# A change to a kernel

A Trainium2 kernel in Tile for eight cores. Each change is traced through the code before it is run; then its result is given, and at the end why.

## The inputs

From the reference program:

~~~python
kernel_name = 'mk_seq_preln_d1_jaxref_r4_d73c2d'
_drawn_inputs = setup_float32
def setup_float32(seed: int=0):
    np.random.seed(seed)
    _w = jnp.asarray
    def _L0_attn_setup():
        import jax, jax.numpy as jnp
        import numpy as np
        D_MODEL = 256
        NUM_HEADS = 16
        B, S = (1, 1024)
        key = jax.random.key(0)
        kx, kq, kk, kv, ko = jax.random.split(key, 5)
        std = (1.0 / D_MODEL) ** 0.5
        def trunc(k):
            return std * jax.random.truncated_normal(k, -3.0, 3.0, (D_MODEL, D_MODEL), dtype=jnp.float32)
        return {'x': jax.random.normal(kx, (B, S, D_MODEL), dtype=jnp.float32), 'W_Q': trunc(kq), 'W_K': trunc(kk), 'W_V': trunc(kv), 'W_O': trunc(ko)}
    _L0_attn_in = _L0_attn_setup()
    def _L0_ffn_setup():
        import jax, jax.numpy as jnp
        import numpy as np
        HIDDEN = 256
        MOE_FF = 128
        SHARED_FF = 704
        NUM_EXPERTS = 16
        TOP_K = 2
        NORM_TOPK = True
        key = jax.random.key(0)
        ks = jax.random.split(key, 8)
        s = 0.02
        return {'layer_input': jax.random.normal(ks[0], (1, 512, HIDDEN), dtype=jnp.float32), 'gate_w': jax.random.normal(ks[1], (NUM_EXPERTS, HIDDEN), dtype=jnp.float32) * s, 'w_gate_up': jax.random.normal(ks[2], (NUM_EXPERTS, HIDDEN, 2 * MOE_FF), dtype=jnp.float32) * s, 'w_down': jax.random.normal(ks[3], (NUM_EXPERTS, MOE_FF, HIDDEN), dtype=jnp.float32) * s, 'shared_w_gate': jax.random.normal(ks[4], (SHARED_FF, HIDDEN), dtype=jnp.float32) * s, 'shared_w_up': jax.random.normal(ks[5], (SHARED_FF, HIDDEN), dtype=jnp.float32) * s, 'shared_w_down': jax.random.normal(ks[6], (HIDDEN, SHARED_FF), dtype=jnp.float32) * s, 'shared_gate_w': jax.random.normal(ks[7], (1, HIDDEN), dtype=jnp.float32) * s}
    _L0_ffn_in = _L0_ffn_setup()
    _d = {'L0_attn_x': _L0_attn_in['x'], 'L0_attn_W_Q': _L0_attn_in['W_Q'], 'L0_attn_W_K': _L0_attn_in['W_K'], 'L0_attn_W_V': _L0_attn_in['W_V'], 'L0_attn_W_O': _L0_attn_in['W_O'], 'L0_ffn_gate_w': _L0_ffn_in['gate_w'], 'L0_ffn_w_gate_up': _L0_ffn_in['w_gate_up'], 'L0_ffn_w_down': _L0_ffn_in['w_down'], 'L0_ffn_shared_w_gate': _L0_ffn_in['shared_w_gate'], 'L0_ffn_shared_w_up': _L0_ffn_in['shared_w_up'], 'L0_ffn_shared_w_down': _L0_ffn_in['shared_w_down'], 'L0_ffn_shared_gate_w': _L0_ffn_in['shared_gate_w']}
    _x0 = _d['L0_attn_x']
    _d['L0_attn_x'] = jax.random.normal(jax.random.fold_in(jax.random.key(0), 1), (8, 512, 256), dtype=_x0.dtype)
    del _x0
    return _d
def setup_float32(seed=0):
    import zlib
    import numpy as np
    out = dict(_drawn_inputs(seed))
    spreads = {}
    factors = {'L0_ffn_gate_w': 7.261,
     'L0_ffn_w_gate_up': 6.734,
     'L0_ffn_w_down': 6.73,
     'L0_ffn_shared_w_gate': 4.117,
     'L0_ffn_shared_w_up': 4.06,
     'L0_ffn_shared_w_down': 4.078,
     'L0_ffn_shared_gate_w': 8.0}
    for name, (base, spread) in spreads.items():
        noise = np.random.default_rng([zlib.crc32(name.encode()), seed]).standard_normal(out[name].shape)
        drawn = base * np.exp(spread * noise) if base else spread * noise
        out[name] = jnp.asarray(drawn.astype(out[name].dtype))
    for name, factor in factors.items():
        out[name] = (out[name] * factor).astype(out[name].dtype)
    return out
def setup_inputs():
    return {k: jnp.asarray(v).astype(jnp.bfloat16) for k, v in setup_float32(0).items()}
~~~

## The kernel

This version passes the check below.

~~~python
from contextlib import ExitStack
import concourse.bass as bass
import concourse.tile as tile
from concourse import mybir
from concourse.masks import make_identity
BF = mybir.dt.bfloat16
HF = mybir.dt.float16
F32 = mybir.dt.float32
ALU = mybir.AluOpType
ACT = mybir.ActivationFunctionType
P = 128
S = 512
D = 256
NT = 4
H = 16
E = 16
FF = 704
FB = 6
EPS = 1e-5
DEN_MIN = 1e-20
DEN_MAX = 1e30
BIG = 3.0e38
SILU_FROM = 2
GUARD = 128
FLAG = (0, 16, 0, 0)
def input_shard_spec():
    return {"L0_attn_x": (("core_a", "core_b", "hbm"), None, None)}
class Kernel:
    def __init__(self, tc, ins, outs, ctx):
        self.tc, self.nc, self.ins, self.out = tc, tc.nc, ins, outs[0]
        self.kept = {}
        self.late = []
        self.redo = False
        self.pool = ctx.enter_context(tc.tile_pool(name="main", bufs=1))
        self.wk = ctx.enter_context(tc.tile_pool(name="work", bufs=2))
        self.dram = ctx.enter_context(tc.tile_pool(name="dram", bufs=1, space=bass.MemoryType.DRAM))
        self.ps = ctx.enter_context(tc.tile_pool(name="ps", bufs=1, space=bass.MemoryType.PSUM))
    def sb(self, shape, dt, name):
        if name not in self.kept:
            self.kept[name] = self.pool.tile(shape, dt, name=name)
        return self.kept[name]
    def gu(self, shape, dt):
        return self.ps.tile(shape, dt, name="gu", bufs=2)
    def one(self, shape, dt):
        return self.ps.tile(shape, dt, name="acc", bufs=1)
    def sc(self, shape, dt):
        return self.ps.tile(shape, dt, name="sc", bufs=4)
    def load(self):
        nc, ins, sb = self.nc, self.ins, self.sb
        self.wkT = sb([P, 2, H, 32], BF, "wkT")
        self.wqT = sb([P, 2, H, 32], BF, "wqT")
        nc.vector.memset(self.wkT[:], 0.0)
        nc.vector.memset(self.wqT[:], 0.0)
        self.x = sb([P, NT, D], BF, "x")
        x = ins["L0_attn_x"][0].rearrange("(i p) d -> p i d", p=P)
        nc.sync.dma_start(out=self.x[:, 0:1], in_=x[:, 0:1])
        self.wraw = {}
        for k, eng in (("K", nc.scalar), ("Q", nc.sync), ("V", nc.sync), ("O", nc.sync)):
            if k == "V":
                nc.sync.dma_start(out=self.x[:, 1:], in_=x[:, 1:])
            t = sb([P, 2, D], BF, "w" + k)
            eng.dma_start(out=t[:], in_=ins["L0_attn_W_" + k].rearrange("(t p) d -> p t d", p=P))
            self.wraw[k] = t
        self.gw = sb([32, D], BF, "gw")
        nc.vector.memset(self.gw[:], 0.0)
        nc.sync.dma_start(out=self.gw[0:E, :], in_=ins["L0_ffn_gate_w"][:, :])
        nc.sync.dma_start(out=self.gw[E : E + 1, :], in_=ins["L0_ffn_shared_gate_w"][:, :])
        self.sgT = sb([P, 2, FB * P], BF, "sgT")
        self.suT = sb([P, 2, FB * P], BF, "suT")
        for t, k in ((self.sgT, "L0_ffn_shared_w_gate"), (self.suT, "L0_ffn_shared_w_up")):
            for dk in range(2):
                nc.sync.dma_start_transpose(out=t[:, dk, 0:FF], in_=ins[k][:, dk * P : (dk + 1) * P])
        self.sdr = sb([P, 2, FF], BF, "sdr")
        nc.sync.dma_start(out=self.sdr[:], in_=ins["L0_ffn_shared_w_down"].rearrange("(t p) f -> p t f", p=P))
        self.wgu = sb([P, E, 2, 256], BF, "wgu")
        self.wdn = sb([P, E, D], BF, "wdn")
        for q in range(4):
            for e in range(4 * q, 4 * q + 4, 2):
                nc.sync.dma_start(
                    out=self.wgu[:, e : e + 2],
                    in_=ins["L0_ffn_w_gate_up"][e : e + 2].rearrange("e (k p) f -> p e k f", p=P),
                )
            nc.sync.dma_start(
                out=self.wdn[:, 4 * q : 4 * q + 4],
                in_=ins["L0_ffn_w_down"][4 * q : 4 * q + 4].rearrange("e f d -> f e d"),
            )
    def warm(self, n):
        nc = self.nc
        if not hasattr(self, "z"):
            self.z = self.sb([P, 256], BF, "warm")
            nc.vector.memset(self.z[:], 0.0)
        pm = self.ps.tile([P, D], F32, name="acc", bufs=1)
        for _ in range(n):
            nc.tensor.matmul(pm[:], lhsT=self.z[:, 0:P], rhs=self.z[:], start=True, stop=True)
    def constants(self):
        nc, sb = self.nc, self.sb
        self.ident = sb([P, P], BF, "ident")
        make_identity(nc, self.ident[:])
        self.idh = sb([P, P], HF, "idh")
        nc.vector.tensor_copy(self.idh[:], self.ident[:])
        nc.vector.memset(sb([P, 1], BF, "one")[:], 1.0)
        self.mhalf = sb([P, NT], F32, "mhalf")
        nc.vector.memset(self.mhalf[:], -0.5)
        self.eps = sb([P, NT], F32, "eps")
        nc.vector.memset(self.eps[:], EPS)
        self.wvT = sb([P, 2, D], BF, "wvT")
        self.woT = sb([P, 2, D], BF, "woT")
        self.qT = [sb([P, 4, P], HF, f"qT{t}") for t in range(NT)]
        self.kT = [sb([P, 4, P], HF, f"kT{t}") for t in range(NT)]
        self.stat = [None] * NT
        self.xn = sb([P, NT, D], HF, "xn")
    def more_constants(self):
        nc, sb = self.nc, self.sb
        self.vaug = sb([P, NT, H, 17], HF, "vaug")
        self.causal = sb([P, P], BF, "causal")
        nc.gpsimd.memset(self.causal[:], 1.0)
        nc.gpsimd.affine_select(
            out=self.causal[:], in_=self.causal[:], pattern=[[1, P]],
            compare_op=ALU.is_ge, fill=0.0, base=0, channel_multiplier=-1,
        )
        nc.gpsimd.memset(self.vaug[:, :, :, 16:17], 1.0)
        nc.gpsimd.memset(sb([P, D + FLAG[1]], BF, "ob_1")[:], 0.0)
        self.sdT = sb([P, FB, D], BF, "sdT")
        for t in (self.sgT, self.suT):
            nc.gpsimd.memset(t[:, :, FF:], 0.0)
        nc.gpsimd.memset(self.sdT[64:P, FB - 1, :], 0.0)
        self.rep = [sb([P, 8], F32, f"rep{p}") for p in range(NT)]
        for p in range(NT):
            nc.gpsimd.memset(self.rep[p][:], BIG)
    def stats(self, x, n, tag):
        nc = self.nc
        st = self.wk.tile([P, n, 6], F32, name=tag + "st")
        mv = self.wk.tile([P, n, 2], F32, name=tag + "mv")
        rs = self.wk.tile([P, n], F32, name=tag + "rs")
        for i in range(n):
            nc.vector.bn_stats(out=st[:, i, :], in_=x[:, i, :])
        for i in range(n):
            nc.vector.bn_aggr(out=mv[:, i, :], in_=st[:, i, :])
        nc.gpsimd.tensor_tensor(out=rs[:], in0=mv[:, :, 1], in1=self.eps[:, 0:n], op=ALU.add)
        nc.gpsimd.tensor_tensor(out=rs[:], in0=rs[:], in1=self.mhalf[:, 0:n], op=ALU.pow)
        return mv, rs
    def transposes(self, pt, pieces, ident=None):
        ident = ident or self.ident
        for i, src in pieces:
            r, c = src.shape
            self.nc.tensor.transpose(pt[0:c, i, 0:r], src, ident[0:r, 0:r])
    def ln1(self, lo, hi):
        mv, rs = self.stats(self.x[:, lo:hi], hi - lo, f"ln1{lo}")
        for i in range(lo, hi):
            self.stat[i] = (mv[:, i - lo, 0:1], rs[:, i - lo : i - lo + 1])
    def norm1(self, t):
        self.nc.vector.tensor_scalar(
            out=self.xn[:, t, :], in0=self.x[:, t, :], scalar1=self.stat[t][0], scalar2=self.stat[t][1],
            op0=ALU.subtract, op1=ALU.mult,
        )
    def qkv_weights(self, k, alloc):
        nc, w = self.nc, self.wraw[k]
        pt = alloc([P, 8, P], BF)
        self.transposes(pt, [(2 * dk + o, w[:, o, dk * P : (dk + 1) * P]) for dk in range(2) for o in range(2)])
        yield
        if k in "QK":
            dst = self.wqT if k == "Q" else self.wkT
            for dk in range(2):
                (nc.vector.tensor_copy if k == "Q" else nc.scalar.copy)(
                    dst[:, dk, :, 0:16], pt[:, 2 * dk : 2 * dk + 2, :].rearrange("p t (h e) -> p (t h) e", e=16)
                )
        else:
            dst = self.wvT if k == "V" else self.woT
            copy = nc.scalar.copy
            copy(dst[:].rearrange("p a b -> p (a b)"), pt[:, 0:4, :].rearrange("p a b -> p (a b)"))
        yield
    def qkv(self, t):
        nc, xn = self.nc, self.xn
        pt = (self.one if t == 1 else self.sc)([P, 8, P], HF)
        self.transposes(pt, [(dk, xn[:, t, dk * P : (dk + 1) * P]) for dk in range(2)], self.idh)
        yield
        xnT = self.wk.tile([P, 2, P], HF, name="xnT", bufs=4)
        (nc.scalar.copy if t >= 2 else nc.vector.tensor_copy)(xnT[:], pt[:, 0:2, :])
        yield
        for wT, dst in ((self.wkT, self.kT), (self.wqT, self.qT)):
            pm = self.sc([P, 4, P], F32)
            for g in range(4):
                for dk in range(2):
                    nc.tensor.matmul(
                        pm[:, g, :], lhsT=wT[:, dk, 4 * g : 4 * g + 4, :].rearrange("p h e -> p (h e)"),
                        rhs=xnT[:, dk, :], start=dk == 0, stop=dk == 1,
                    )
            if dst is self.qT or t == 1:
                nc.scalar.copy(dst[t][:], pm[:])
            else:
                nc.vector.tensor_copy(dst[t][:], pm[:])
        pm = (self.sc if t else self.gu)([P, S], F32)
        for dk in range(2):
            nc.tensor.matmul(
                pm[:, 0:D], lhsT=xnT[:, dk, :], rhs=self.wvT[:, dk, :], start=dk == 0, stop=dk == 1,
            )
        nc.scalar.copy(self.vaug[:, t, :, 0:16], pm[:, 0:D].rearrange("p (h e) -> p h e", e=16))
        yield
    def gate_weights(self):
        nc = self.nc
        self.gwT = self.sb([P, 2, 32], BF, "gwT")
        pt = self.gu([P, 8, P], BF)
        self.transposes(pt, [(dk, self.gw[:, dk * P : (dk + 1) * P]) for dk in range(2)])
        yield
        nc.vector.tensor_copy(self.gwT[:], pt[:, 0:2, 0:32])
        yield
    def down_weights(self, f0):
        nc = self.nc
        pt = (self.sc if f0 else self.gu)([P, 8, P], BF)
        self.transposes(
            pt,
            [
                ((f - f0) * 2 + t, self.sdr[:, t, f * P : f * P + (P if f < 5 else 64)])
                for f in range(f0, f0 + 3) for t in range(2)
            ],
        )
        yield
        n = 3 if f0 == 0 else 2
        nc.vector.tensor_copy(
            self.sdT[:, f0 : f0 + n, :].rearrange("p f d -> p (f d)"),
            pt[:, 0 : 2 * n, :].rearrange("p a b -> p (a b)"),
        )
        if f0:
            nc.vector.tensor_copy(self.sdT[0:64, 5, :], pt[0:64, 4:6, :].rearrange("p a b -> p (a b)"))
        yield
    GS = (4, 2, 1, 1)
    def scores(self, p, m):
        nc = self.nc
        nb, gs = p + 1, self.GS[p]
        scs = [self.sc([P, gs, nb, P], F32) for _ in range(4)]
        for gi in range(gs):
            for kt in range(nb):
                for j in range(4):
                    r = slice(32 * j, 32 * j + 32)
                    nc.tensor.matmul(
                        scs[j][:, gi, kt, :], lhsT=self.kT[kt][r, m * gs + gi, :], rhs=self.qT[p][r, m * gs + gi, :],
                        start=True, stop=True,
                    )
        self.pr[p, m] = self.wk.tile([P, 4, gs, nb, P], BF, name="pr", bufs=3)
        self.scs = scs
    def exps(self, p, m, js):
        nc, pr, gs = self.nc, self.pr[p, m], self.GS[p]
        for j in js:
            nc.scalar.activation(out=pr[:, j], in_=self.scs[j][:], func=ACT.Exp, scale=0.25)
            if p == 0 and not self.redo:
                nc.vector.tensor_tensor(
                    out=pr[:, j, :, p, :], in0=pr[:, j, :, p, :],
                    in1=self.causal[:].unsqueeze(1).to_broadcast([P, gs, P]), op=ALU.mult,
                )
    def mask(self, p, m, j):
        pr = self.pr[p, m]
        self.nc.gpsimd.affine_select(
            out=pr[:, j : j + 2, :, p, :], in_=pr[:, j : j + 2, :, p, :], pattern=[[0, 2], [0, self.GS[p]], [1, P]],
            compare_op=ALU.is_ge, fill=0.0, base=0, channel_multiplier=-1,
        )
    def new_py(self, p):
        bank = self.ps.tile([P, S], F32, name="py", bufs=1)
        self.py[p] = bank[:, 0 : H * 17].rearrange("p (h e) -> p h e", e=17)
        self.rest[p] = bank[:, H * 17 :]
    def values(self, p, m):
        nc = self.nc
        nb, gs = p + 1, self.GS[p]
        if m == 0 and p < 2:
            self.new_py(p)
        py = self.py[p]
        pr = self.pr[p, m]
        for j in range(4):
            for gi in range(gs):
                h = 4 * (m * gs + gi) + j
                for kt in range(nb):
                    nc.tensor.matmul(
                        py[:, h, :], lhsT=pr[:, j, gi, kt, :], rhs=self.vaug[:, kt, h, :],
                        start=m == 0 and j == 0 and gi == 0 and kt == 0, stop=kt == nb - 1, skip_group_check=True,
                    )
    def safe(self, p, py):
        nc = self.nc
        ok = self.wk.tile([P, H], F32, name="ok")
        nc.vector.tensor_scalar(out=ok[:], in0=py[:, :, 16], scalar1=DEN_MAX, scalar2=None, op0=ALU.is_le)
        nc.vector.scalar_tensor_tensor(
            out=self.sb([P, NT, H], BF, "flags")[:, p, :], in0=py[:, :, 16], scalar=DEN_MIN, in1=ok[:],
            op0=ALU.is_ge, op1=ALU.mult,
        )
    def count_safe(self, every):
        nc = self.nc
        pf = self.sc([1, 8], F32)
        nc.tensor.matmul(pf[:], lhsT=self.sb([P, 1], BF, "one")[:], rhs=every[:, :, D], start=True, stop=True)
        yield
        self.count = self.sb([1, 1], mybir.dt.int32, "count")
        nc.vector.tensor_reduce(out=self.count[:], in_=pf[:], axis=mybir.AxisListType.X, op=ALU.min)
        yield
    def subtract_max(self):
        nc, wk = self.nc, self.wk
        kb = self.sb([P, 4], F32, "kb")
        kc = self.sb([P, 1], F32, "kc")
        nc.gpsimd.memset(kb[:], 0.0)
        nc.gpsimd.affine_select(
            out=kb[:], in_=kb[:], pattern=[[-32, 4]], compare_op=ALU.not_equal, fill=64.0, base=-16,
            channel_multiplier=1,
        )
        nc.vector.tensor_reduce(out=kc[:], in_=kb[:], axis=mybir.AxisListType.X, op=ALU.add)
        fut = self.sb([P, P], F32, "future")
        nc.gpsimd.memset(fut[:], 0.0)
        nc.gpsimd.affine_select(
            out=fut[:], in_=fut[:], pattern=[[-1, P]], compare_op=ALU.is_ge, fill=-BIG, base=0, channel_multiplier=1,
        )
        for p in range(NT):
            nb = p + 1
            mm = wk.tile([P, 4, 4, 32], HF, name="mm")
            nc.vector.memset(mm[:], 0.0)
            for g in range(4):
                for j in range(4):
                    r = slice(32 * j, 32 * j + 32)
                    sc = self.sc([P, nb, P], F32)
                    for kt in range(nb):
                        nc.tensor.matmul(
                            sc[:, kt, :], lhsT=self.qT[p][r, g, :], rhs=self.kT[kt][r, g, :], start=True, stop=True
                        )
                    dg = wk.tile([P, P], F32, name="dg")
                    mx = wk.tile([P, 2], F32, name="mx")
                    nc.vector.tensor_tensor(out=dg[:], in0=sc[:, p, :], in1=fut[:], op=ALU.add)
                    nc.vector.tensor_reduce(out=mx[:, 0:1], in_=dg[:], axis=mybir.AxisListType.X, op=ALU.max)
                    if p:
                        nc.vector.tensor_reduce(
                            out=mx[:, 1:2], in_=sc[:, 0:p, :], axis=mybir.AxisListType.XY, op=ALU.max
                        )
                        nc.vector.tensor_tensor(out=mx[:, 0:1], in0=mx[:, 0:1], in1=mx[:, 1:2], op=ALU.max)
                    nc.vector.tensor_scalar(
                        out=mm[:, g, j, 16:17], in0=mx[:, 0:1], scalar1=-1.0 / 64, scalar2=None, op0=ALU.mult
                    )
            pt = self.sc([P, 4, P], HF)
            self.transposes(
                pt, [(g, mm[:, g].rearrange("p a b -> p (a b)")) for g in range(4)], self.idh
            )
            nc.vector.tensor_tensor(out=self.qT[p][:], in0=self.qT[p][:], in1=pt[:], op=ALU.add)
        for t in range(NT):
            nc.vector.tensor_scalar(
                out=self.kT[t][:], in0=self.kT[t][:], scalar1=kc[:], scalar2=None, op0=ALU.add
            )
    def once_more(self, send, store):
        self.redo, inc = True, 0
        self.subtract_max()
        for p in range(NT):
            for m in range(4 // self.GS[p]):
                self.scores(p, m)
                self.exps(p, m, range(4))
                self.mask(p, m, 0)
                self.mask(p, m, 2)
                self.values(p, m)
            for _ in self.chain(p):
                pass
            for u in range(len(self.UNITS)):
                self.gate(p, u)
                self.up(p, u)
                self.flush()
                self.down(p, u, 0)
                self.down(p, u, 1)
            inc += send(p)
        store(inc)
        self.redo = False
    def chain(self, p):
        nc, wk = self.nc, self.wk
        py = self.py[p]
        alloc = self.one if p == 0 else self.sc
        rd = wk.tile([P, H], F32, name="rd")
        nc.vector.reciprocal(out=rd[:], in_=py[:, :, 16])
        yn = wk.tile([P, H, 16], HF, name="yn")
        nc.vector.tensor_tensor(
            out=yn[:], in0=py[:, :, 0:16], in1=rd[:].unsqueeze(2).to_broadcast([P, H, 16]), op=ALU.mult
        )
        if not self.redo and p < NT - 1:
            self.safe(p, py)
        if p in (1, 2):
            self.new_py(p + 1)
        yield
        def small(n, dt):
            if p not in (1, 2):
                return alloc([P, n], dt)[:]
            rest = self.rest[p + 1]
            return rest[:, 0:n] if dt == F32 else rest[:, 0 : n // 2].bitcast(dt)
        yf = yn[:].rearrange("p h e -> p (h e)")
        pt = small(2 * P, HF).rearrange("p (a b) -> p a b", b=P)
        self.transposes(pt, [(dk, yf[:, dk * P : (dk + 1) * P]) for dk in range(2)], self.idh)
        yield
        yT = wk.tile([P, 2, P], HF, name="yT")
        nc.vector.tensor_copy(yT[:], pt)
        yield
        po = alloc([P, D], F32)
        for g in range(2):
            nc.tensor.matmul(po[:], lhsT=yT[:, g, :], rhs=self.woT[:, g, :], start=g == 0, stop=g == 1)
        yield
        x1 = self.sb([P, 1, D], F32, f"x1_{p}")
        nc.vector.tensor_tensor(out=x1[:, 0, :], in0=po[:], in1=self.x[:, p, :], op=ALU.add)
        mv, rs = self.stats(x1, 1, "ln2")
        yield
        xh = wk.tile([P, D], HF, name="xh")
        nc.vector.tensor_scalar(
            out=xh[:], in0=x1[:, 0, :], scalar1=mv[:, 0, 0:1], scalar2=rs[:, 0:1], op0=ALU.subtract, op1=ALU.mult
        )
        yield
        pt = small(2 * P, HF).rearrange("p (a b) -> p a b", b=P)
        self.transposes(pt, [(dk, xh[:, dk * P : (dk + 1) * P]) for dk in range(2)], self.idh)
        yield
        xT = self.sb([P, 2, P], HF, f"xT_{p}")
        nc.vector.tensor_copy(xT[:], pt)
        w2 = self.sb([P, 2], F32, f"w2_{p}")
        cB = self.sb([P, E, P], BF, f"cB_{p}")
        self.st[p] = (x1, xT, w2, cB)
        yield
        pl = small(32, F32)
        for i in range(2):
            nc.tensor.matmul(pl, lhsT=xT[:, i, :], rhs=self.gwT[:, i, :], start=i == 0, stop=i == 1)
        yield
        lg = wk.tile([P, 32], F32, name="lg")
        top = wk.tile([P, 8], F32, name="top")
        mr = wk.tile([P, E], F32, name="mr")
        th = wk.tile([P, 2], F32, name="th")
        tn = wk.tile([P, 1], F32, name="tn")
        m1 = wk.tile([P, E], F32, name="m1")
        cb = wk.tile([P, E], BF, name="cb")
        f = 0.5 if p < SILU_FROM else 1.0
        nc.vector.tensor_copy(lg[:], pl)
        nc.vector.max(out=top[:], in_=lg[:, 0:E])
        nc.vector.tensor_tensor(out=lg[:, E + 1 : E + 2], in0=top[:, 1:2], in1=top[:, 0:1], op=ALU.subtract)
        nc.scalar.activation(out=th[:], in_=lg[:, E : E + 2], func=ACT.Tanh, scale=0.5)
        nc.vector.tensor_copy(self.rep[p][:, 0:2], top[:, 0:2])
        nc.vector.match_replace(out=mr[:], in_to_replace=self.rep[p][:], in_values=lg[:, 0:E], imm_value=-BIG)
        yield
        nc.vector.tensor_scalar(
            out=w2[:], in0=th[:], scalar1=0.5 * f, scalar2=0.5 * f, op0=ALU.mult, op1=ALU.add
        )
        nc.vector.tensor_scalar(out=tn[:], in0=th[:, 1:2], scalar1=-f, scalar2=None, op0=ALU.mult)
        nc.vector.tensor_scalar(
            out=mr[:], in0=mr[:], scalar1=-BIG, scalar2=w2[:, 1:2], op0=ALU.is_equal, op1=ALU.mult
        )
        nc.vector.tensor_scalar(
            out=m1[:], in0=lg[:, 0:E], scalar1=top[:, 0:1], scalar2=tn[:, 0:1], op0=ALU.is_equal, op1=ALU.mult
        )
        nc.vector.tensor_tensor(out=cb[:], in0=mr[:], in1=m1[:], op=ALU.add)
        yield
        if p == 0:
            pb = self.sc([P, 4, P], F32)
            for e in range(4):
                nc.tensor.matmul(
                    pb[:, e, :], lhsT=cb[:, e : e + 1].to_broadcast([P, P]), rhs=self.ident[:], start=True, stop=True
                )
            nc.scalar.copy(cB[:, 0:4, :], pb[:])
        e0 = 0 if p else 4
        pc = small(P, BF).unsqueeze(1)
        self.transposes(pc, [(0, cb[:])])
        yield
        cT = wk.tile([E, P], BF, name="cT")
        nc.vector.tensor_copy(cT[:], pc[0:E, 0, :])
        if f"cd_{p}" not in self.kept:
            self.kept[f"cd_{p}"] = self.dram.tile([E, P], BF, name=f"cd_{p}")
        cd = self.kept[f"cd_{p}"]
        dma = nc.scalar if self.redo else nc.sync
        dma.dma_start(out=cd[:], in_=cT[:])
        dma.dma_start(out=cB[:, e0:], in_=cd[e0:].partition_broadcast(P))
        yield
    UNITS = [("s", 0, 3), ("s", 3, 3)] + [("e", e, 4) for e in range(0, E, 4)]
    def up_mm(self, p, u, gi, part=None):
        kind, b, n = self.UNITS[u]
        xT = self.st[p][1]
        ps = (self.sc if p >= SILU_FROM and u % 2 else self.gu)([P, 4, P], F32)
        for i in part or range(n):
            for dk in range(2):
                if kind == "s":
                    w = (self.sgT, self.suT)[gi][:, dk, (b + i) * P : (b + i + 1) * P]
                else:
                    w = self.wgu[:, b + i, dk, gi * P : (gi + 1) * P]
                self.nc.tensor.matmul(ps[:, i, :], lhsT=w, rhs=xT[:, dk, :], start=dk == 0, stop=dk == 1)
        return ps
    def gate(self, p, u):
        kind, b, n = self.UNITS[u]
        g = self.up_mm(p, u, 0)
        t = self.wk.tile([P, 4, P], BF, name="t", bufs=4)
        if p < SILU_FROM:
            tg = self.wk.tile([P, 4, P], HF, name="tg", bufs=2)
            self.nc.scalar.activation(out=tg[:, 0:n], in_=g[:, 0:n], func=ACT.Tanh, scale=0.5)
            self.nc.vector.scalar_tensor_tensor(
                out=t[:, 0:n], in0=tg[:, 0:n], scalar=1.0, in1=g[:, 0:n], op0=ALU.add, op1=ALU.mult
            )
        else:
            self.nc.scalar.activation(out=t[:, 0:n], in_=g[:, 0:n], func=ACT.Silu)
        if kind == "e" and p >= SILU_FROM:
            tc = self.wk.tile([P, 4, P], BF, name="tc", bufs=3)
            self.nc.vector.tensor_tensor(out=tc[:], in0=t[:], in1=self.st[p][3][:, b : b + 4, :], op=ALU.mult)
            t = tc
        self.t[p, u] = t
    def up(self, p, u):
        nc = self.nc
        kind, b, n = self.UNITS[u]
        t = self.t[p, u]
        if p == NT - 1 and u == len(self.UNITS) - 1:
            self.h[p, u] = h = [self.wk.tile([P, 2, P], BF, name=f"h{i}", bufs=1) for i in range(2)]
            for i in range(2):
                ups = self.up_mm(p, u, 1, range(2 * i, 2 * i + 2))
                nc.vector.tensor_tensor(
                    out=h[i][:], in0=ups[:, 2 * i : 2 * i + 2], in1=t[:, 2 * i : 2 * i + 2], op=ALU.mult
                )
            return
        ups = self.up_mm(p, u, 1)
        h = self.wk.tile([P, 4, P], BF, name="h", bufs=4)
        self.h[p, u] = h
        if kind == "s" or p >= SILU_FROM:
            nc.vector.tensor_tensor(out=h[:, 0:n], in0=ups[:, 0:n], in1=t[:, 0:n], op=ALU.mult)
            return
        cu = self.wk.tile([P, 4, P], BF, name="cu", bufs=3)
        nc.vector.tensor_tensor(out=cu[:], in0=ups[:], in1=self.st[p][3][:, b : b + 4, :], op=ALU.mult)
        self.late.append((h, t, cu))
    def flush(self):
        for h, t, cu in self.late:
            for i in (0, 2):
                self.nc.gpsimd.tensor_tensor(
                    out=h[:, i : i + 2], in0=t[:, i : i + 2], in1=cu[:, i : i + 2], op=ALU.mult
                )
        self.late = []
    def down(self, p, u, half):
        nc, wk = self.nc, self.wk
        x1, xT, w2, cB = self.st[p]
        kind, b, m = self.UNITS[u]
        h = self.h[p, u]
        if b == 0 and half == 0:
            self.acc = self.ps.tile([P, D], F32, name="py" if p >= 2 and kind == "s" and not self.redo else "acc", bufs=1)
        acc = self.acc
        n = FB if kind == "s" else E
        for i in (range(0, 2), range(2, m))[half]:
            wd = self.sdT[:, b + i, :] if kind == "s" else self.wdn[:, b + i, :]
            hi = h[i // 2][:, i % 2, :] if isinstance(h, list) else h[:, i, :]
            nc.tensor.matmul(acc[:], lhsT=hi, rhs=wd, start=b + i == 0, stop=b + i == n - 1)
        if half == 1 and kind == "s" and b + m == FB:
            self.r = self.sb([P, D], F32, f"r{p % 2}")
            nc.vector.scalar_tensor_tensor(
                out=self.r[:], in0=acc[:], scalar=w2[:, 0:1], in1=x1[:, 0, :], op0=ALU.mult, op1=ALU.add
            )
        if half == 1 and kind == "e" and b + m == E:
            ob = self.ob[p] = self.sb([P, D + FLAG[p]], BF, f"ob_{p}")
            nc.vector.tensor_tensor(out=ob[:, 0:D], in0=acc[:], in1=self.r[:], op=ALU.add)
def kernel(tc, ins, outs):
    nc = tc.nc
    with ExitStack() as ctx:
        k = Kernel(tc, ins, outs, ctx)
        k.py, k.rest, k.st, k.ob, k.pr, k.h, k.t = {}, {}, {}, {}, {}, {}, {}
        every = [k.sb([P, 8, D + FLAG[p % NT]], BF, f"every_{p}") for p in range(2 * NT)]
        ctx.enter_context(tc.manual_schedule())
        k.warm(13)
        k.load()
        k.constants()
        k.ln1(0, 1)
        k.norm1(0)
        k.more_constants()
        gens = {}
        def go(name):
            if name not in gens:
                kind, i = name[:-1], name[-1]
                gens[name] = {
                    "w": lambda: k.qkv_weights(i, k.sc if i == "V" else k.gu),
                    "q": lambda: k.qkv(int(i)),
                    "gw": lambda: k.gate_weights(),
                    "sd": lambda: k.down_weights(3 * int(i)),
                    "c": lambda: k.chain(int(i)),
                    "k": lambda: k.count_safe(every[1]),
                }[kind]()
            next(gens[name])
        def do(text):
            for w in text.split():
                if w == "W":
                    k.warm(4)
                elif w[0] == "l":
                    k.ln1(int(w[1]), (2, NT)[int(w[1]) - 1])
                elif w == "S":
                    k.safe(3, k.py[3])
                elif w == "F":
                    fl = k.sb([P, D + FLAG[1]], BF, "ob_1")
                    nc.vector.tensor_reduce(
                        out=fl[:, D : D + 1], in_=k.sb([P, NT, H], BF, "flags")[:], axis=mybir.AxisListType.XY, op=ALU.min
                    )
                elif w[0] in "ABEMn":
                    {
                        "A": k.scores,
                        "B": k.values,
                        "E": lambda p, m, j=None: k.exps(p, m, range(4) if j is None else (j, j + 1)),
                        "M": k.mask,
                        "n": k.norm1,
                    }[w[0]](*(int(i) for i in w[1:]))
                else:
                    go(w)
        def parts(p):
            return ((0, P),) if p < NT - 1 else ((0, P // 2), (P // 2, P))
        incs = {}
        def send(p):
            for lo, hi in parts(p):
                incs[p, lo] = cc.remote_dma_broadcast_einops(
                    every[p][lo:hi], k.ob[p][lo:hi], remote_sem=cc.sems[p + (lo > 0)], repeat="R p f -> S p R f"
                )
        def store(p):
            for lo, hi in parts(p):
                cc.wait_inc(cc.sems[p + (lo > 0)], incs[p, lo], acquire=[every[p][lo:hi]])
                nc.sync.dma_start(
                    out=k.out[:, p * P + lo : p * P + hi, :].rearrange("r p d -> p r d"), in_=every[p][lo:hi, :, 0:D]
                )
        def send_again(p):
            return cc.remote_dma_broadcast_einops(
                every[NT + p][:], k.ob[p][:], remote_sem=cc.sems[NT + 1], repeat="R p f -> S p R f"
            )
        def store_again(inc):
            cc.wait_inc(cc.sems[NT + 1], inc, acquire=[every[NT + p][:] for p in range(NT)])
            for p in range(NT):
                nc.scalar.dma_start(
                    out=k.out[:, p * P : (p + 1) * P, :].rearrange("r p d -> p r d"), in_=every[NT + p][:, :, 0:D]
                )
        do("wK wQ q0 wK q0 wQ l1 wV wV q0 gw0 gw0 n1 l2 A00 q1 q1 E00 q1 B00 wO wO c0 A10 E10 c0 c0")
        do("c0 M100 c0 M102 A11 E11 sd0 c0 c0 B10 c0 sd0 c0 n2 n3 M110 M112")
        NU = 6
        N = 2 * NU * NT
        LAG = 4
        pre, mid, side = ({n: [] for n in range(N + LAG)} for _ in range(3))
        side[0] += ["q2", "q3", "q2", "q3", "c0", "B11"]
        pre[1] += ["c0"]
        side[1] += ["sd1", "sd1", "q2"]
        side[2] += ["c0"]
        pre[3] += ["c0"]
        side[3] += ["q3"]
        for p, halves in ((2, (4, 6, 8, 10)), (3, (12, 14, 18, 20))):
            for m, n in enumerate(halves):
                side[n] += [f"A{p}{m}", f"E{p}{m}0"]
                pre[n + 1] += [f"E{p}{m}2", f"M{p}{m}0", f"M{p}{m}2"]
                side[n + 3].append(f"B{p}{m}")
        for p, when in (
            (1, "p2 s3 p4 s5 p6 m7 s8 p9 s9 p10 s10 s12 s12"),
            (2, "p14 s15 p16 s17 p18 m19 m20 m20 s20 p21 p22 m23 m23"),
            (3, "p24 m25 m25 s25 p26 m27 m29 m29 s29 p30 s30 m33 m33"),
        ):
            for w in when.split():
                {"p": pre, "s": side, "m": mid}[w[0]][int(w[1:])].append(f"c{p}")
        pre[24].append("S")
        pre[25].append("F")
        side[42].append("k0")
        pre[43].append("k0")
        downs = [[] for _ in range(N + LAG)]
        for i in range(N):
            downs[i + 4 if i < 36 else max(i + LAG, 35 + 4)].append(i)
        sent = []
        for n in range(N + LAG):
            if n == 8:
                cc = ctx.enter_context(
                    tc.collective(replica_groups=[list(range(8))], shared_outs=[e[:] for e in every], sems=NT + 2)
                )
            k.flush()
            do(" ".join(pre[n]))
            for i in downs[n]:
                p, u = divmod(i // 2, NU)
                k.down(p, u, i % 2)
                if u == NU - 1 and i % 2:
                    send(p)
                    sent.append((n, p))
            if sent and (n >= sent[0][0] + 6 or n == N + LAG - 1):
                store(sent.pop(0)[1])
            do(" ".join(mid[n]))
            if n < N:
                i = {N - 3: N - 2, N - 2: N - 3}.get(n, n)
                p, u = divmod(i // 2, NU)
                (k.up if i % 2 else k.gate)(p, u)
            do(" ".join(side[n]))
        count = nc.values_load(
            k.count[0:1, 0:1], min_val=0, max_val=P, skip_runtime_bounds_check_because="a count of partitions, only compared"
        )
        with tc.If(count < GUARD):
            k.once_more(send_again, store_again)
~~~

## The check

Each version is built for the chip and then run in the instruction-level simulator with its race detector on. The run must end, and the outputs must be finite and agree with the reference within bounds. A version can fail by a data race, a semaphore race, a deadlock, NaN or inf, wrong values, a read of memory that it has not written, or a refusal by the build. The simulator fills memory that was never written with NaN and refuses most reads of bytes that still belong to an earlier tile. Tile gives a tile its slot at its first write; tiles of one tag take their slots in the order in which the code first writes them, while other ready work may be reordered; a deadlock over slots is found when the kernel is built.

## Change 1, to the kernel above

~~~diff
--- before.py
+++ after.py
@@ -101,8 +101,6 @@
         nc.vector.memset(sb([P, 1], BF, "one")[:], 1.0)
         self.mhalf = sb([P, NT], F32, "mhalf")
         nc.vector.memset(self.mhalf[:], -0.5)
-        self.eps = sb([P, NT], F32, "eps")
-        nc.vector.memset(self.eps[:], EPS)
         self.wvT = sb([P, 2, D], BF, "wvT")
         self.woT = sb([P, 2, D], BF, "woT")
         self.qT = [sb([P, 4, P], HF, f"qT{t}") for t in range(NT)]
@@ -136,7 +134,7 @@
             nc.vector.bn_stats(out=st[:, i, :], in_=x[:, i, :])
         for i in range(n):
             nc.vector.bn_aggr(out=mv[:, i, :], in_=st[:, i, :])
-        nc.gpsimd.tensor_tensor(out=rs[:], in0=mv[:, :, 1], in1=self.eps[:, 0:n], op=ALU.add)
+        nc.vector.tensor_scalar(out=rs[:], in0=mv[:, :, 1], scalar1=EPS, scalar2=None, op0=ALU.add)
         nc.gpsimd.tensor_tensor(out=rs[:], in0=rs[:], in1=self.mhalf[:, 0:n], op=ALU.pow)
         return mv, rs
     def transposes(self, pt, pieces, ident=None):
@@ -149,7 +147,7 @@
         for i in range(lo, hi):
             self.stat[i] = (mv[:, i - lo, 0:1], rs[:, i - lo : i - lo + 1])
     def norm1(self, t):
-        self.nc.vector.tensor_scalar(
+        (self.nc.gpsimd if t >= 2 else self.nc.vector).tensor_scalar(
             out=self.xn[:, t, :], in0=self.x[:, t, :], scalar1=self.stat[t][0], scalar2=self.stat[t][1],
             op0=ALU.subtract, op1=ALU.mult,
         )
@@ -171,30 +169,39 @@
         yield
     def qkv(self, t):
         nc, xn = self.nc, self.xn
-        pt = (self.one if t == 1 else self.sc)([P, 8, P], HF)
+        early = self.gu if t >= 2 else self.sc
+        pt = (self.one if t == 1 else early)([P, 8, P], HF)
         self.transposes(pt, [(dk, xn[:, t, dk * P : (dk + 1) * P]) for dk in range(2)], self.idh)
         yield
         xnT = self.wk.tile([P, 2, P], HF, name="xnT", bufs=4)
-        (nc.scalar.copy if t >= 2 else nc.vector.tensor_copy)(xnT[:], pt[:, 0:2, :])
+        nc.vector.tensor_copy(xnT[:], pt[:, 0:2, :])
         yield
         for wT, dst in ((self.wkT, self.kT), (self.wqT, self.qT)):
-            pm = self.sc([P, 4, P], F32)
+            pm = (self.sc if t == 3 and dst is self.qT else early)([P, 4, P], F32)
             for g in range(4):
                 for dk in range(2):
                     nc.tensor.matmul(
                         pm[:, g, :], lhsT=wT[:, dk, 4 * g : 4 * g + 4, :].rearrange("p h e -> p (h e)"),
                         rhs=xnT[:, dk, :], start=dk == 0, stop=dk == 1,
                     )
-            if dst is self.qT or t == 1:
+            if t >= 2:
+                yield
+            if t == 2 or (dst is self.kT and t != 1):
+                nc.vector.tensor_copy(dst[t][:], pm[:])
+            else:
                 nc.scalar.copy(dst[t][:], pm[:])
-            else:
-                nc.vector.tensor_copy(dst[t][:], pm[:])
-        pm = (self.sc if t else self.gu)([P, S], F32)
+            if t >= 2:
+                yield
+        pm = (self.gu if t in (0, 2) else self.sc)([P, S], F32)
         for dk in range(2):
             nc.tensor.matmul(
                 pm[:, 0:D], lhsT=xnT[:, dk, :], rhs=self.wvT[:, dk, :], start=dk == 0, stop=dk == 1,
             )
-        nc.scalar.copy(self.vaug[:, t, :, 0:16], pm[:, 0:D].rearrange("p (h e) -> p h e", e=16))
+        if t >= 2:
+            yield
+        (nc.vector.tensor_copy if t == 2 else nc.scalar.copy)(
+            self.vaug[:, t, :, 0:16], pm[:, 0:D].rearrange("p (h e) -> p h e", e=16)
+        )
         yield
     def gate_weights(self):
         nc = self.nc
@@ -367,7 +374,7 @@
         nc.vector.tensor_tensor(
             out=yn[:], in0=py[:, :, 0:16], in1=rd[:].unsqueeze(2).to_broadcast([P, H, 16]), op=ALU.mult
         )
-        if not self.redo and p < NT - 1:
+        if not self.redo and p in (1, 2):
             self.safe(p, py)
         if p in (1, 2):
             self.new_py(p + 1)
@@ -383,6 +390,8 @@
         yield
         yT = wk.tile([P, 2, P], HF, name="yT")
         nc.vector.tensor_copy(yT[:], pt)
+        if not self.redo and p == 0:
+            self.safe(p, py)
         yield
         po = alloc([P, D], F32)
         for g in range(2):
@@ -609,18 +618,18 @@
                 nc.scalar.dma_start(
                     out=k.out[:, p * P : (p + 1) * P, :].rearrange("r p d -> p r d"), in_=every[NT + p][:, :, 0:D]
                 )
-        do("wK wQ q0 wK q0 wQ l1 wV wV q0 gw0 gw0 n1 l2 A00 q1 q1 E00 q1 B00 wO wO c0 A10 E10 c0 c0")
-        do("c0 M100 c0 M102 A11 E11 sd0 c0 c0 B10 c0 sd0 c0 n2 n3 M110 M112")
+        do("wK wQ q0 wK q0 wQ l1 wV wV q0 gw0 gw0 n1 l2 A00 q1 q1 E00 q1 n2 n3 q2 q2 B00 q2 wO wO c0 q2 c0 c0 q2 q2")
+        do("A10 E10 c0 M100 c0 q2 q2 M102 A11 E11 q3 q3 c0 c0 q3 q3 B10 c0 c0 M110 M112")
         NU = 6
         N = 2 * NU * NT
         LAG = 4
         pre, mid, side = ({n: [] for n in range(N + LAG)} for _ in range(3))
-        side[0] += ["q2", "q3", "q2", "q3", "c0", "B11"]
+        side[0] += ["c0", "B11"]
         pre[1] += ["c0"]
-        side[1] += ["sd1", "sd1", "q2"]
+        side[1] += ["sd1", "sd1", "q3", "q3"]
         side[2] += ["c0"]
         pre[3] += ["c0"]
-        side[3] += ["q3"]
+        side[3] += ["q3", "q3"]
         for p, halves in ((2, (4, 6, 8, 10)), (3, (12, 14, 18, 20))):
             for m, n in enumerate(halves):
                 side[n] += [f"A{p}{m}", f"E{p}{m}0"]
~~~

### Trace

1. The diff, in order.
 - `constants`: the `eps` tile and its memset go.
 - `stats`: the add of EPS moves from GpSimd to VectorE with an immediate, on SBUF tiles `mv` and `rs`.
 - `norm1`: t = 2, 3 move to GpSimd, on `x`, `xn` and `stat`.
 - `qkv`: PSUM tags change (`gu` or `sc`), copies change engine, and t >= 2 gains five yields.
 - `chain`: `safe(0, py)` moves from before the first yield to the third part.
 - The two `do` strings are reordered.
 - `side[0]`, `side[1]` and `side[3]` change.

2. Does anything still read `eps`? Its only reader was the replaced line in `stats`. The new `tensor_scalar` reads fp32 `mv[:, :, 1]` and writes fp32 `rs`, both in SBUF; an fp32 immediate is a legal VectorE scalar. The GpSimd `pow` that follows reads `rs` across engines, and Tile supplies that semaphore. This hunk closes.

3. Is `norm1` legal on GpSimd? `x`, `mv`, `rs` and `xn` are all SBUF tiles. The Trainium skill's PSUM page bars GpSimd from PSUM only, and no PSUM operand appears here. `n2 n3` come after `l2`, which sets `stat[2]` and `stat[3]`, and before the first `q2`. The order of the writes holds.

4. Does each `qkv` generator get enough steps? For t = 2 the parts are: transposes (1), `xnT` copy (2), K matmuls (3), K copy (4), Q matmuls (5), Q copy (6), V matmuls (7), V copy (8).
 - `q2` in the first string: `q2 q2`, `q2`, `q2`, `q2 q2`, which is 6. The second string has `q2 q2`, so 8.
 - `q3`: 2 + 2 in the second string, 2 in `side[1]`, 2 in `side[3]`, so 8.
 - `q0` and `q1` keep three parts each and are called three times.
 `A20` is in `side[4]` and `A30` in `side[12]`, after both generators end. The counts agree.

5. Can the two `gu` slots block? First writes in order:
 - wK (1), wQ (2), the V matmul of `q0` (3), gw0 (4);
 - q2 transposes (5), q2 K (6), wO (7), q2 Q (8), q2 V (9);
 - q3 transposes (10), q3 K (11), then the gates and ups.

 Tile 6 takes the slot of 4, read by the second `gw0`, or that of 3, read by the third `q0`. Tile 7 takes that of 5, read by the second `q2`. Tile 8 takes that of 6, read by the fourth `q2`, or that of 7, read by the second `wO`. Tile 9 takes the other of these two. Tile 10 takes that of 8, read by the sixth `q2`; tile 11 takes that of 9, read by the eighth `q2`. The gate of tick 0 takes that of 10, read by the second `q3`. Each reader is written before the tile that reuses its slot, so no cycle appears.

6. And the four `sc` slots? `A00` fills four and `E00` reads them before the third `q1` writes K, Q and V there, each copied at once. `A10` and `A11` are each followed by `E10` and `E11`. In `side[1]`, `sd1` is read by the second `sd1`, and q3's Q tile by the sixth `q3`. `side[3]` writes and copies q3's V before `A20` in `side[4]`. No cycle here either.

7. Does the moved `safe(0, py)` read a recycled bank? Tag `py` has one buffer. `new_py(1)` comes in `values(1, 0)`, that is `B10` in the second string. The third `c0` stands in the first string, so the read is traced before that reuse. `chain(0)` has 13 parts; the calls are 3 + 6 + `side[0]`, `pre[1]`, `side[2]`, `pre[3]` = 13. Nothing lost.

8. Which tokens did the reordered strings drop? The old second string held `sd0` twice: `A11 E11 sd0 c0 c0 B10 c0 sd0 c0`. The new one reads `A11 E11 q3 q3 c0 c0 q3 q3 B10 c0 c0 M110 M112`. The new first string has no `sd0`, and neither do `side[0]` to `side[3]`; `side[1]` holds only `sd1 sd1`. No other line builds or steps `sd0`.

9. Who else writes `sdT[:, 0:3, :]`? `down_weights(0)` has `f0 = 0`, `n = 3`, and was the writer of blocks 0 to 2. `down_weights(3)` writes `sdT[:, 3:5, :]` and `sdT[0:64, 5, :]`. `more_constants` only clears `self.sdT[64:P, FB - 1, :]`. Blocks 0, 1 and 2, which are 3 × 256 bf16 = 1536 bytes on each partition, are left with no writer. `sdT` comes from pool "main" under its own name with `bufs=1`, and `sb` keeps it, so no earlier tile leaves data there.

10. Who reads them first? `downs[4]` holds 0, so at n = 4 `k.down(0, 0, 0)` runs: kind "s", b = 0, i = 0 and 1, `wd = self.sdT[:, 0, :]` and then `[:, 1, :]`. The next half reads block 2. These are moving operands of matmuls into `acc`, over all 128 partitions. The bytes hold the NaN fill, so `acc` becomes NaN in all 256 columns whatever `h` holds. `self.r` adds `acc` times `w2`, then `ob` adds `r`, and the broadcast sends it out. Every p reads the same blocks, so all outputs are affected.

11. Weighing: the engine moves, tag changes and slot orders close. The missing `sd0` is met on every schedule. Tile has already placed `sdT` through its partial writes, so the build has an address and no cycle to refuse. The unwritten read shows itself through the fill, as NaN in the first shared-expert down projection, long before a comparison. The cause is an unwritten read and the forecast symptom is NaN; a report under the read itself is the nearest alternative.

Verdict before the run: it produces NaN or inf (chance of passing: 3 in 100).

### Result

The version read memory that it had not written, or went out of bounds.

~~~text
concourse.bass_interp.WorkerFailure: Worker process crashed during simulation: 1 (exit code 1), 2 (exit code 1), 3 (exit code 1), 4 (exit code 1), 5 (exit code 1), 6 (exit code 1), 7 (exit code 1), 8 (exit code 1)
Worker 1 raised RuntimeError: Attempt to read data for sbuf tensor sdT_209 (id: 49) accessed memory that's uninitialized
(The other workers' errors are in this exception's `raised`, and on stderr.)
~~~

## Trying a fix

Steps 8 to 10 found this fault: the message's uninitialized read of `sdT_209` is the read by `down(0, 0, 0)` of block 0, whose writer `down_weights(0)` lost both `sd0` tokens. The repair restores the two tokens once q3's K tile has been copied.

~~~diff
--- before.py
+++ after.py
@@ -620,5 +620,5 @@
                 )
         do("wK wQ q0 wK q0 wQ l1 wV wV q0 gw0 gw0 n1 l2 A00 q1 q1 E00 q1 n2 n3 q2 q2 B00 q2 wO wO c0 q2 c0 c0 q2 q2")
-        do("A10 E10 c0 M100 c0 q2 q2 M102 A11 E11 q3 q3 c0 c0 q3 q3 B10 c0 c0 M110 M112")
+        do("A10 E10 c0 M100 c0 q2 q2 M102 A11 E11 q3 q3 c0 c0 q3 q3 B10 c0 sd0 c0 sd0 M110 M112")
         NU = 6
         N = 2 * NU * NT
~~~

The first `sd0` transposes six pieces into `gu`, reusing q3's transpose slot, already read; the second copies blocks 0 to 2 before tick 4 reads them. The gate of tick 0 then takes q3's K slot, read by the fourth `q3`, and the up of tick 1 takes that of `sd0`. No tile is added and the nine `c0` calls stay. A fault hidden behind the old stop is the remaining risk, and a small one. Chance of passing: 92 in 100.

The patched version passed the check.

The pass confirms that the two restored `sd0` tokens cure the unwritten read and that the gu slots still turn over; the patched version was not run on a chip. Beside the needed write, the patch adds only the turn of its tile in the `gu` slots, and no part of the change is given up. "No tile is added" is false: `sd0` allocates one more `gu` tile, in the existing two slots. By the code, `side[1]`, beside `sd1`, would have been another place (not run).

## Why change 1 failed

The rule comes from the check: bytes that no instruction has written may not be read by a matmul, so every byte of `sdT` that a matmul reads must be written before that read. The passing kernel was protected by the two `sd0` tokens in its second `do` string.

A chip would be harmed (not run): by the code, 384 of the 704 rows of the transposed shared down weights would be whatever bytes lay in SBUF.

The trace in hindsight. The cause was right, the forecast symptom was not: the run stopped on the read itself. Steps 8 and 9 decided it, and the patched version, which restores only the dropped tokens, passed.

Step 10 is false in "so `acc` becomes NaN": the simulator refused the operand, and no product was formed. Step 11 is false in "The unwritten read shows itself through the fill, as NaN", though it named a report under the read itself as the nearest alternative. Where step 8 says that `side[1]` holds only `sd1 sd1`, that is so of its `sd` tokens alone: it also holds `q3 q3`.

The recounts hold: 8 parts of `q2` and `q3`, 13 of `c0`, 1536 bytes, `downs[4]`. The first run settles that the build finished with the slot orders of steps 5 and 6. The patched version's pass settles that they also run to the end with the `gu` tile of `sd0` put in after tile 11.

To carry over. When a change rewrites a schedule string, count each generator's tokens in the old and new schedules, and for any that vanish find which bytes lose their only writer. In this run the simulator stopped a read of such bytes as uninitialized before its NaN fill could spread.
